# A change to a kernel

A Trainium2 kernel in raw Bass. Each change is traced through the code before it is run; then its result is given, and at the end why.

## The inputs

The reference program's inputs, by name, type and shape:

~~~text
x: float32 [8, 1024, 128]
adj: float32 [8, 1024, 1024]
nodemask: int32 [8, 1024]
L0_gnn_W_w: float32 [128, 128]
L0_gnn_W_b: float32 [128]
L0_gnn_a_w: float32 [256]
L0_gnn_a_b: float32 []
L1_gnn_Wr1: float32 [128, 128]
L1_gnn_Wx1: float32 [128, 128]
L1_gnn_b1: float32 [128]
L1_gnn_g1: float32 [128]
L1_gnn_be1: float32 [128]
L1_gnn_Wr2: float32 [128, 128]
L1_gnn_Wx2: float32 [128, 128]
L1_gnn_b2: float32 [128]
L1_gnn_g2: float32 [128]
L1_gnn_be2: float32 [128]
L1_gnn_Wr3: float32 [128, 128]
L1_gnn_Wx3: float32 [128, 128]
L1_gnn_b3: float32 [128]
L1_gnn_g3: float32 [128]
L1_gnn_be3: float32 [128]
L1_gnn_Wl: float32 [384, 128]
L1_gnn_bl: float32 [128]
L2_gnn_weight: float32 [128, 128]
L2_gnn_bias: float32 [128]
L3_gnn_U: float32 [128, 128]
~~~

## The kernel

This version passes the check below. Parts that the changes do not touch are left out, as marked.

~~~python
import itertools
from contextlib import ExitStack
import concourse.bass as bass
from concourse import mybir
ALU = mybir.AluOpType
ACT = mybir.ActivationFunctionType
F32 = mybir.dt.float32
BF16 = mybir.dt.bfloat16
F16 = mybir.dt.float16
I32 = mybir.dt.int32
F8 = mybir.dt.float8e5
U16 = mybir.dt.uint16
AX = mybir.AxisListType.X
P = 128
HALF = 512
LN_EPS = 1e-5
# ... lines 17 to 23 stand in the diff
ROWS_OF_LAYER = {1: [(g, jb) for g in (0, 1) for jb in range(8)], 2: [(g, jb) for g in (2, 3) for jb in range(8)]}
FLAG_MAX = 0x43000000
class Shapes:
    def __init__(self, x, adj):
        self.B, self.N, self.D = x.shape
        self.NB = self.N // P
        self.T = self.B * self.NB
        self.NH = self.N // HALF
        self.HB = HALF // P
        assert self.D == P and self.B % 2 == 0 and self.N % HALF == 0
def per_pair(engine, B, body):
    if B > 2:
        with engine.Fori(0, B // 2 - 1) as g:
            for parity in range(2):
                body(g * 2 + parity, parity, False)
    for parity in range(2):
        body(B - 2 + parity, parity, parity == 1)
def block_rows(tensor3, b, nb):
    g = tensor3[b] if isinstance(b, int) else tensor3[bass.ds(b, 1)].rearrange("o m n -> (o m) n")
    return g[nb * P:(nb + 1) * P, :]
def graph(tensor3, b):
    if isinstance(b, int):
        return tensor3[b].rearrange("(t p) n -> p t n", p=P)
    return tensor3[bass.ds(b, 1)].rearrange("o (t p) n -> p (o t) n", p=P)
def tiles(tensor, b, nb):
    return tensor[:, bass.ds(b * nb, nb)] if not isinstance(b, int) else tensor[:, b * nb:(b + 1) * nb]
def along_features(col, d):
    return col.unsqueeze(2).to_broadcast([P, col.shape[1], d])
def along_tiles(row, t):
    return row.unsqueeze(1).to_broadcast([P, t, row.shape[1]])
def norm_buffers(sb, sem, tag, NB):
    return dict(stat=sb(f"{tag}_stat", [P, 3, NB], F32), part=sb(f"{tag}_part", [P, NB, 6], F32), pair=sb(f"{tag}_pair", [P, NB, 2], F32),
                mean_ready=sem(f"{tag}_mean_ready"), std_ready=sem(f"{tag}_std_ready"), scale_ready=sem(f"{tag}_scale_ready"),
                passed=sem(f"{tag}_passed"))
def norm_mean(nc, dve, x, w):
    v = nc.vector
    for t in range(x.shape[1]):
        v.bn_stats(w["part"][:, t, :], x[:, t, :])
    dve.drain()
    for t in range(x.shape[1]):
        last = v.bn_aggr(w["pair"][:, t, :], w["part"][:, t, :])
    last.then_inc(w["mean_ready"], 1)
def norm_scale(nc, dve, w, b):
    s, v = w["stat"], nc.vector
    dve.wait_ge(w["std_ready"], b + 1)
    v.reciprocal(s[:, 1, :], s[:, 0, :])
    dve.drain()
    v.scalar_tensor_tensor(s[:, 2, :], s[:, 1, :], -1.0, w["pair"][:, :, 0], ALU.mult, ALU.mult).then_inc(w["scale_ready"], 1)
# ... lines 72 to 99 left out
    def sem(self, name):
        self.sems.append(self.nc.alloc_semaphore(f"{self.tag}_{name}"))
        return self.sems[-1]
# ... lines 103 to 117 left out
def attention_phase(nc, z, A, K):
    B, N, NB, D, T = z.B, z.N, z.NB, z.D, z.T
# ... lines 120 to 124 left out
    with Scope(nc, "att") as s:
# ... lines 126 to 166 left out
        with nc.Block() as block:
# ... lines 168 to 319 left out
            def _(dve):
# ... lines 321 to 343 left out
                def finish(i, k):
# ... lines 345 to 356 left out
                    for e in range(4):
                        xs = K["X"][:, tile + e, :]
                        last = v.scalar_tensor_tensor(xs, a[:, e // 2, e % 2, 0:D], q4[:, 2, e // 2, e % 2:e % 2 + 1], xs,
                                                      ALU.mult, ALU.add)
                    dve.drain().then_inc(sums_done, 1)
                dve.wait_ge(small_loaded, 16 * 5)
                for half in range(2):
                    last = v.tensor_copy(abc[:, half, :], acol[:, half:half + 1].to_broadcast([P, P]))
                last.then_inc(abc_ready, 1)
                mean(0)
                scale(0)
                dve.wait_ge(v_done, 1)
                v.tensor_copy(av[:], pv)
                v.tensor_copy(ac[:, 0:2], pc[:, 0:2])
                dve.drain()
                v.tensor_tensor(ac[:, 0:1], ac[:, 0:1], ab[:], ALU.add)
                dve.drain()
                score_sums(0)
                mean(1)
                scale(1)
                dve.wait_ge(shapes_ready, 1)
                v.tensor_copy(K["back8"][:, N - P:N], dstep[:], saturate=False)
                v.tensor_copy(K["fore8"][:, 0:P], dfore[:], saturate=False)
                v.tensor_scalar(K["minus8"][:], K["ident16"][:], -1.0, None, ALU.mult, saturate=False)
                v.tensor_copy(K["ident8"][:], K["ident16"][:], saturate=False)
                v.tensor_scalar(K["big8"][:], K["ident16"][:], 4096.0, None, ALU.mult, saturate=False)
                v.tensor_copy(K["low8"][:], dlow[:], saturate=False)
                for i in range(B):
                    bits(i, 0)
                    bits(i, 1)
                    if i + 1 < B:
                        score_sums(i + 1)
                    if i + 2 < B:
                        mean(i + 2)
                    bits(i, 2)
                    bits(i, 3)
                    finish(i, 0)
                    if i + 2 < B:
                        scale(i + 2)
                    finish(i, 1)
                    if i == 1:
                        dve.wait_ge(mask_loaded, 16)
                        v.tensor_copy(maskf, maski[:]).then_inc(mask_ready, 1)
                dve.wait_ge(mask_turned, 1)
                v.tensor_copy(K["mask"][:], pm)
                dve.drain()
                v.tensor_tensor(K["mask2"][:], K["mask"][:], K["mask"][:], ALU.mult)
# ... lines 404 to 410 stand in the diff
    by_vector = [4, 3, 2, 1] + [0] * (NB - 4)
    first, second, third = range(0, 3), range(3, 6), range(6, 8)
    def own_pieces(nb):
        return [(lo, min(lo + HALF, N)) for lo in range(nb * P, N, HALF)]
    def far_pieces(nb):
        f0 = (nb + 1) * P
        return [(lo, min(lo + HALF, N)) for lo in range(f0, N, HALF)]
    with Scope(nc, "rem") as s:
        cand = [s.sb(f"cand{i}", [P, B, 2 * P], F16) for i in range(2)]
        final = [s.sb(f"final{i}", [P, B, 2 * P], BF16) for i in range(2)]
        entry = [s.sb(f"entry{i}", [P, B, 2 * P], BF16) for i in range(2)]
        stays = s.sb("stays", [P, B, N], F8)
        stay_stored = [s.sem(f"stay_stored{b}") for b in range(B)]
        hit = s.sb("hit", [P, B, 2 * P], BF16)
        dist = [s.sb(f"dist{i}", [P, N], F16) for i in range(TF)]
        w = s.sb("w", [P, 19, B], F32)
# ... lines 427 to 433 stand in the diff
        shift = [s.sb(f"shift{i}", [P, B], F32) for i in range(2)]
        minus1, minus4096 = s.sb("minus1", [P, 1], F32), s.sb("minus4096", [P, 1], F32)
        moved = s.sb("moved", [P, B], BF16)
        flag = s.sb("flag", [1, 1], F32)
        flag_bits = flag[:].bitcast(I32)
        ring = [s.ps(f"ring{i}", [P, 2 * HALF]) for i in range(RING)]
        pl = s.ps("pl", [P, HALF // B, B])
        pk = s.ps("pk", [P, HALF // B, B])
        minus_ready, pl_clear = s.sem("minus_ready"), s.sem("pl_clear")
        ring_ready, ring_free, cand_ready = s.sem("ring_ready"), s.sem("ring_free"), s.sem("cand_ready")
        par_ready, hit_ready, lost_ready, moved_ready, flag_sum, flag_ready = (s.sem(n) for n in (
            "par_ready", "hit_ready", "lost_ready", "moved_ready", "flag_sum", "flag_ready"))
        spar, shit, slost = s.sem("slow_par"), s.sem("slow_hit"), s.sem("slow_lost")
        far_params, far_ready, far_stay, cur_ready, pl_summed = (s.sem(n) for n in (
            "far_params", "far_ready", "far_stay", "cur_ready", "pl_summed"))
        def of_block(name, nb):
            return K[name][:].rearrange("p (b t) -> p t b", t=NB)[:, nb, :]
        def column(name, nb, b):
            return K[name][:, b * NB + nb:b * NB + nb + 1]
        def current_number(nb, b):
            return sum(B - k for k in by_vector[:nb]) + b + 1
        def own_number(nb, b):
# ... lines 456 to 461 stand in the diff
            @block.sync
            def _(sp):
                for nb in range(NB - 1):
                    n0, f0 = nb * P, (nb + 1) * P
                    for b in range(B):
                        sp.wait_ge(far_stay, nb * B + b + 1)
                        sp.dma_start(T8[:, b, nb + 1:NB, n0:f0], stays[:, b, P:N - n0].rearrange("p (m n) -> p m n", n=P))\
                            .then_inc(stay_stored[b], 16)
                for b in range(B):
                    sp.wait_ge(stay_stored[b], 16 * (NB - 1))
            @block.tensor
            def _(pe):
                t = nc.tensor
                slot = itertools.count()
                def take():
                    q = next(slot)
                    if q >= RING:
                        pe.wait_ge(ring_free, q - RING + 1)
                    return ring[q % RING]
                def add(out, lhsT, rhs):
                    return t.matmul(out, lhsT, rhs, start=False, stop=True, skip_group_check=True)
                def codes(nb, c):
                    o = take()
                    n0 = nb * P
                    for e in range(4):
                        b = 4 * c + e
                        blocks = (list(range(nb + 1, NB)) if nb >= SPLIT else [nb + 1]) + [nb]
                        for mb in blocks:
                            k = P if mb == nb else wide(nb)
                            u0 = N - P if mb == nb else N - 2 * P if mb == nb + 1 else 0
                            t.matmul(o[:, e * 2 * P:e * 2 * P + k], T8[:, b, mb, n0:n0 + P], K["back8"][:, u0:u0 + k],
                                     start=(mb == blocks[0]), stop=False)
                        t.matmul(o[:, e * 2 * P:e * 2 * P + wide(nb)], K["big8"][:], T8[:, b, nb, n0:n0 + wide(nb)], start=False, stop=False)
                        mm = t.matmul(o[:, e * 2 * P:e * 2 * P + P], K["low8"][:], K["minus8"][:], start=False, stop=True)
                    mm.then_inc(ring_ready, 1)
                def row_counts(nb):
                    for b in range(B):
                        for mb in range(nb, NB if nb >= SPLIT else nb + 2):
                            add(pl[:, nb, b:b + 1], T8[:, b, mb, nb * P:(nb + 1) * P], K["ones8"][:, 0:1])
                def row_counts_beyond(nb):
                    for b in range(B):
                        for mb in range(nb + 2, NB):
                            add(beyond_counts(nb)[:, b:b + 1], T8[:, b, mb, nb * P:(nb + 1) * P], K["ones8"][:, 0:1])
                def near_counts(nb):
                    for b in range(B):
                        add(pl[:, nb + 1, b:b + 1], T8[:, b, nb, (nb + 1) * P:(nb + 2) * P], K["ones8"][:, 0:1])
                def far_codes(nb, graphs):
                    n0, f0 = nb * P, (nb + 1) * P
                    for b in graphs:
                        if f0 < N:
                            o = take()
                        for lo, hi in far_pieces(nb):
                            for mb in range(NB - 1, lo // P - 1, -1):
                                top = min(hi, (mb + 1) * P)
                                u0 = lo - mb * P + N - P
                                mm = t.matmul(o[:, lo - f0:top - f0], T8[:, b, mb, n0:n0 + P], K["back8"][:, u0:u0 + top - lo],
                                              start=(mb == NB - 1), stop=(mb == lo // P))
                        if f0 < N:
                            mm.then_inc(ring_ready, 1)
                def current(nb, graphs):
                    for b in graphs:
                        if b >= B - by_vector[nb]:
                            continue
                        pe.wait_ge(far_stay, nb * B + b + 1)
                        n0 = nb * P
                        o = take()
                        for lo, hi in own_pieces(nb):
                            t.matmul(o[:, lo - n0:hi - n0], K["ident8"][:], T8[:, b, nb, lo:hi], start=True, stop=False)
                            mm = t.matmul(o[:, lo - n0:hi - n0], K["ident8"][:], stays[:, b, lo - n0:hi - n0], start=False, stop=True)
                        mm.then_inc(ring_ready, 1)
                def far_counts(nb, graphs):
                    for b in graphs:
                        if b >= B - by_vector[nb]:
                            pe.wait_ge(own_ready, own_number(nb, b))
                        else:
                            pe.wait_ge(cur_ready, current_number(nb, b))
                        for jb in range(nb + 2, NB):
                            add(pl[:, jb, b:b + 1], T8[:, b, nb, jb * P:(jb + 1) * P], K["ones8"][:, 0:1])
                        if nb < LOW:
                            for jb in range(LOW, NB):
                                add(pl[:, NB + jb - LOW, b:b + 1], T8[:, b, nb, jb * P:(jb + 1) * P], K["ones8"][:, 0:1])
                def lost(nb, spans, par, hits, n, done):
                    i = nb % 2
                    pe.wait_ge(par, n)
                    for h in spans:
                        sl = slice(h * P, (h + 1) * P)
                        for b in range(B):
                            t.matmul(pk[:, h, b:b + 1], final[i][:, b, sl], ev[:, b:b + 1], start=(h == 0 and b == 0), stop=False,
                                     skip_group_check=True)
                            add(pk[:, h, b:b + 1], entry[i][:, b, sl], sp_[:, b:b + 1])
                    for g in range(2):
                        pe.wait_ge(hits, 2 * n - 1 + g)
                        for h in spans:
# ... lines 555 to 597 stand in the diff
                        pe.drain().then_inc(pl_summed, 1)
                        far_codes(nb, first)
                    pe.wait_ge(flag_ready, nb + 1)
                    go = pe.value_load(flag_bits, min_val=0, max_val=FLAG_MAX)
                    with pe.If(go > 0):
                        with pe.Fori(0, SLOW) as k:
                            lost(nb, spans, spar, shit, k + 1, slost)
            @block.scalar
            def _(act):
                a = nc.scalar
                slot = itertools.count()
                cast = itertools.count()
                def take():
                    q = next(slot)
                    act.wait_ge(ring_ready, q + 1)
                    return ring[q % RING]
                def codes(nb, c):
                    if nb < SPLIT:
                        act.wait_ge(bias_ready, nb + 1)
                    o = take()
                    if nb < SPLIT:
                        for e in range(4):
                            b = 4 * c + e
                            last = a.activation(cand[nb % 2][:, b, 0:wide(nb)], o[:, e * 2 * P:e * 2 * P + wide(nb)],
                                                ACT.Identity, bias=beyond[nb % 2][:, b:b + 1])
                        last.then_inc(cand_ready, 1)
                    else:
                        a.activation(cand[nb % 2][:, 4 * c:4 * c + 4, 0:wide(nb)], o[:].rearrange("p (e k) -> p e k", e=4)[:, :, 0:wide(nb)],
                                     ACT.Identity, bias=minus4096[:, 0:1]).then_inc(cand_ready, 1)
                    act.drain().then_inc(ring_free, 1)
                def distances(nb, graphs):
                    act.wait_ge(far_params, nb + 1)
                    for b in graphs:
                        n = next(cast)
                        d = dist[n % TF]
                        if n >= TF:
                            act.wait_ge(far_stay, n - TF + 1)
                        bias = shift[nb % 2][:, b:b + 1]
                        a.activation(d[:, 0:P], cand[nb % 2][:, b, 0:P], ACT.Abs, bias=bias)
                        if nb < NB - 1:
                            o = take()
                            a.activation(d[:, P:N - nb * P], o[:, 0:N - (nb + 1) * P], ACT.Abs, bias=bias)
                            act.drain().then_inc(ring_free, 1)
                        act.drain().then_inc(far_ready, 1)
                def current(nb, graphs):
                    for b in graphs:
                        if b >= B - by_vector[nb]:
                            continue
                        o = take()
                        a.activation(T8[:, b, nb, nb * P:N], o[:, 0:N - nb * P], ACT.Relu, bias=minus1[:, 0:1], saturate=False)
                        act.drain().then_inc(ring_free, 1)
                        act.sem_inc(cur_ready, 1)
                act.wait_ge(minus_ready, 1)
                norm_root(nc, act, K, row, 0)
                for c in range(B // 4):
                    codes(0, c)
                for nb in range(NB):
                    prev = nb - 1
# ... lines 656 to 670 stand in the diff
                norm_apply(nc, act, lambda t: K["X"][:, t, :], K["h"][:], row, 0, first_h)
                distances(NB - 1, range(B))
            @block.vector
            def _(dve):
                v = nc.vector
                num, near, fhh, dn, two, od, c1, base, half, kprev, u, e1, e2, s1, a1, b1, b2, lim10, lim2 = (w[:, i] for i in range(19))
                v.memset(minus1[:], -1.0)
                v.memset(minus4096[:], -4096.0).then_inc(minus_ready, 1)
                v.memset(pl[:], 0.0).then_inc(pl_clear, 1)
                def limits(nb):
                    ok = of_block("maskok", nb)
                    v.tensor_scalar(y16[:], base, 0.5, INT16 - 0.25, ALU.mult, ALU.add)
                    v.scalar_tensor_tensor(dn, base, DENSE_ROW, ok, ALU.is_gt, ALU.mult)
                    v.scalar_tensor_tensor(two, base, 2.0, ok, ALU.is_ge, ALU.mult)
                    v.tensor_scalar(half, base, 0.5, INT16 - 0.25, ALU.mult, ALU.add)
                    v.scalar_tensor_tensor(lim10, base, -DENSE_ROW, ok, ALU.add, ALU.mult)
                    v.scalar_tensor_tensor(lim2, base, -1.0, ok, ALU.add, ALU.mult)
                    dve.drain()
                def parameters(k, ready, last):
                    count = base
                    if k is not None:
                        v.scalar_tensor_tensor(y16[:], k, -0.5, half, ALU.mult, ALU.add)
                        v.tensor_tensor(dn, k, lim10, ALU.is_lt)
                        v.tensor_tensor(two, k, lim2, ALU.is_lt)
                        v.tensor_tensor(num, base, k, ALU.subtract)
                        dve.drain()
                        count = num
                    v.scalar_tensor_tensor(od, y16[:], -2.0, count, ALU.mult, ALU.add)
                    v.scalar_tensor_tensor(c1, y16[:], 1.0, dn, ALU.add, ALU.mult)
                    v.tensor_tensor(sp_[:], two, dn, ALU.subtract)
                    if last:
                        v.tensor_scalar(fhh, y16[:], -INT16, 0.5, ALU.add, ALU.mult)
                    dve.drain()
                    v.scalar_tensor_tensor(ev[:], od, 0.5 - 2.0 * INT16, dn, ALU.is_lt, ALU.mult).then_inc(ready, 1)
                def hits(nb, k, done):
                    for b in range(B):
                        last = v.tensor_scalar(hit[:, b, 0:k], cand[nb % 2][:, b, 0:k], 1.0, c1[:, b:b + 1], ALU.add, ALU.is_equal)
                        if b % 4 == 3:
                            last.then_inc(done, 1)
                def far_parameters(nb, flagged):
                    v.tensor_tensor(u, ev[:], fhh, ALU.mult)
                    v.scalar_tensor_tensor(e1, sp_[:], 31744.0, dn, ALU.mult, ALU.add)
                    v.scalar_tensor_tensor(e2, sp_[:], 32769.0, dn, ALU.mult, ALU.add)
                    v.scalar_tensor_tensor(a1, num, 2048.0, dn, ALU.add, ALU.mult)
                    v.scalar_tensor_tensor(b1, sp_[:], 31744.0, c1, ALU.mult, ALU.add)
                    dve.drain()
                    v.tensor_tensor(near, e1, c1, ALU.subtract)
                    v.scalar_tensor_tensor(of_block("kd", nb), e2, -1.0, u, ALU.add, ALU.add)
                    v.tensor_tensor(b2, b1, u, ALU.subtract)
                    if not flagged:
                        dve.wait_ge(flag_sum, nb + 1)
                        v.tensor_reduce(flag[:], pk[0:1, 2, :], AX, ALU.max)
                        dve.drain().then_inc(flag_ready, 1)
                    dve.drain()
                    v.tensor_tensor(shift[nb % 2][:], near, u, ALU.add)
                    v.tensor_tensor(of_block("kb", nb), b2, a1, ALU.subtract)
                    if nb + 1 < SPLIT:
                        v.scalar_tensor_tensor(s1, pk[:, 1, :], 4096.0, beyond[(nb + 1) % 2][:], ALU.subtract, ALU.subtract)
                    else:
                        v.tensor_copy(s1, pk[:, 1, :])
                    dve.drain()
                def candidates(nb, h):
                    gs, i, k = slice(h * B // 2, (h + 1) * B // 2), nb % 2, wide(nb)
                    dve.wait_ge(cand_ready, 2 * nb + h + 1)
                    v.tensor_scalar(final[i][:, gs, 0:k], cand[i][:, gs, 0:k], 1024.0, None, ALU.is_equal)
                    v.tensor_scalar(entry[i][:, gs, 0:k], cand[i][:, gs, 0:k], 1024.0, None, ALU.is_ge)
                    dve.drain()
                def staying(nb, graphs):
                    n0 = nb * P
                    for b in graphs:
                        n = nb * B + b
                        d = dist[n % TF]
                        dve.wait_ge(far_ready, n + 1)
                        if nb < NB - 1:
                            if nb > 0:
                                dve.wait_ge(stay_stored[b], 16 * nb)
                                if b < B - by_vector[nb - 1]:
                                    dve.wait_ge(cur_ready, current_number(nb - 1, b))
                            if b >= B - by_vector[nb]:
                                rest = T8[:, b, nb, n0:N]
                                v.scalar_tensor_tensor(rest, d[:, 0:N - n0], column("kd", nb, b), rest, ALU.not_equal, ALU.mult,
                                                       saturate=False).then_inc(own_ready, 1)
                            v.tensor_scalar(stays[:, b, 0:N - n0], d[:, 0:N - n0], column("kd", nb, b), None,
                                            ALU.not_equal, saturate=False).then_inc(far_stay, 1)
                        else:
# ... lines 756 to 764 stand in the diff
                for nb in range(NB):
                    prev = nb - 1
                    more = nb < NB - 1
                    dve.wait_ge(pl_summed, nb + 1)
                    if nb > 0:
# ... lines 770 to 792 stand in the diff
                    with dve.If(go > 0):
                        with dve.Fori(0, SLOW) as k:
                            parameters(pk[:, 0, :], spar, True)
                            hits(nb, wide(nb), shit)
                            dve.wait_ge(slost, k + 1)
                        dve.drain()
                        far_parameters(nb, True)
                        for sm in (spar, shit, slost):
                            dve.sem_clear(sm)
                    dve.drain().then_inc(far_params, 1)
                high = K["kb"][:].rearrange("p (b t) -> p t b", t=NB)[:, LOW:NB, :]
                v.tensor_tensor(K["kbhigh"][:], high, lowcount[:], ALU.add)
                staying(NB - 1, range(B))
def turned(T8, b):
    return T8[:, b, 0:4, :].rearrange("p a n -> p (a n)").bitcast(F32)
def row_slot(T8, g, jb):
    return T8[:, 2 * g + jb // 4, 4 + jb % 4, :]
def fuse_phase(nc, z, A, K, scratch):
    B, N, NB, NH, HB, D = z.B, z.N, z.NB, z.NH, z.HB, z.D
    pieces = [(nb, hf * HALF, min((hf + 1) * HALF, (nb + 1) * P)) for nb in range(NB) for hf in range(NH)
              if hf * HALF < (nb + 1) * P]
    low0 = [sum((i + 1) * P for i in range(j)) for j in range(NB + 1)]
    NR, NM = 2, 2
    NC, CB = NB // 2, 2
    NP, NW = len(pieces), NB * NH
    ZW, AW = D + 1, 170
    T8 = K["T8"]
    adjT = K["adj"]
    with Scope(nc, "fuse") as s:
        low = s.sb("low", [P, low0[NB]], BF16)
        dist = [s.sb(f"dist{i}", [P, HALF], F16) for i in range(NR)]
        h = K["h"]
        hT = s.sb("hT", [P, N], F32)
        zz = s.sb("z", [P, NB, ZW], F32)
        o = [s.sb(f"o{i}", [P, NB, D], F32) for i in range(2)]
        junk = s.sb("junk", [P, NB, D], BF16)
        nrm = s.sb("nrm", [P, 5, NB], F32)
        prime = s.sb("prime", [P, 1], F32)
        w = norm_buffers(s.sb, s.sem, "n", NB)
        prank = [s.ps(f"prank{i}", [P, HALF]) for i in range(NR)]
        pmask = [s.ps(f"pmask{i}", [P, HALF]) for i in range(NM)]
        misc = s.ps("misc", [P, HALF])
        miscv = misc[:].rearrange("p (t d) -> p t d", d=D)
        acc = s.ps("acc", [P, 3, HALF])
        accv = acc[:, :, 0:3 * AW].rearrange("p k (e w) -> p k e w", w=AW)
        chunk_loaded = [[s.sem(f"chunk_loaded{i}_{c}") for c in range(NC)] for i in range(2)]
        stored = [s.sem(f"stored{c}") for c in range(NC)]
        rank_ready, dist_ready, dist_done, low_ready = (s.sem(n) for n in ("rank_ready", "dist_ready", "dist_done", "low_ready"))
# ... lines 841 to 865 left out
        with nc.Block() as block:
# ... lines 867 to 987 left out
            def _(act):
# ... lines 989 to 991 left out
                def distances(b, nb):
                    for q in of_block(nb):
                        _, lo, hi = pieces[q]
                        n = b * NP + q
                        act.wait_ge(rank_ready, n + 1)
                        if n >= NR:
                            act.wait_ge(dist_done, n - NR + 1)
                        tile = b * NB + nb
                        bias = K["kb"][:, tile:tile + 1] if lo == 0 else K["kbhigh"][:, nb - NB // 2, b:b + 1]
                        a.activation(dist[n % NR][:, 0:hi - lo], prank[n % NR][:, 0:hi - lo], ACT.Abs, bias=bias)
                        act.drain().then_inc(dist_ready, 1)
# ... lines 1003 to 1027 left out
                distances(0, 0)
                side_copy("turn_h", 0, 0)
                distances(0, 1)
                side_copy("turn_h", 0, 1)
                distances(0, 2)
                distances(0, 3)
                side_copy("z", 0, 0)
                for nb in range(4, NB):
                    distances(0, nb)
                for b in range(B + 1):
                    for st in range(NB):
                        if b + 1 < B:
                            distances(b + 1, st)
# ... lines 1041 to 1148 left out
def layer_phase(nc, z, A, K, scratch, layer, seq, follow):
    B, N, NB, NH, HB, D = z.B, z.N, z.NB, z.NH, z.HB, z.D
# ... lines 1151 to 1157 left out
    with Scope(nc, f"lay{layer}") as s:
# ... lines 1159 to 1183 left out
        with nc.Block() as block:
# ... lines 1185 to 1323 left out
            def _(dve):
# ... lines 1325 to 1369 left out
                def beside(i):
                    for half in range(2):
                        projected(i, half)
                    for half in range(2):
                        into_x(i, half)
                    if i + 1 < B:
                        entry(i + 1)
                batch_columns(nc, dve, K, w, layer - 1)
                entry(0)
                beside(0)
                for i in range(B + 1):
# ... lines 1381 to 1386 left out
                    else:
# ... lines 1388 to 1395 left out
                        if i + 1 < B:
                            beside(i + 1)
# ... lines 1398 to 1402 left out
def gcn_phase(nc, z, A, K, first_loaded):
    B, N, NB, NH, HB, D = z.B, z.N, z.NB, z.NH, z.HB, z.D
    with Scope(nc, "gcn") as s:
# ... lines 1406 to 1428 left out
        with nc.Block() as block:
# ... lines 1430 to 1530 left out
            def _(dve):
                v = nc.vector
                def self_loops(b):
                    adjacency_there(dve, b)
                    for jb in range(NB):
                        own = adjT[b % 2][:, jb, jb * P:(jb + 1) * P]
                        last = v.tensor_tensor(own, own, K["ident"][:], ALU.add)
# ... lines 1538 to 1622 left out
    B, N, NB, NH, HB, D = z.B, z.N, z.NB, z.NH, z.HB, z.D
# ... lines 1624 to 1763 left out
def build_program(nc, A, out):
    z = Shapes(A["x"], A["adj_rows"])
    B, N, D, T = z.B, z.N, z.D, z.T
    scratch = {"keptT": nc.dram_tensor("keptT", (B, N, N), F32, kind="Internal").ap()}
    with ExitStack() as ctx:
# ... lines 1769 to 1789 left out
        with ExitStack() as codes:
            resident("ones8", [P, 4], F8, codes)
            resident("ident8", [P, P], F8, codes)
            resident("low8", [P, P], F8, codes)
            resident("big8", [P, P], F8, codes)
            resident("back8", [P, N], F8, codes)
# ... lines 1796 to 1831 left out
~~~

## The check

Each version is built for the chip and then run in the instruction-level simulator with its race detector on. The run must end, and the outputs must be finite and agree with the reference within bounds. A version can fail by a data race, a semaphore race, a deadlock, NaN or inf, wrong values, a read of memory that it has not written, or a refusal by the build. The simulator fills memory that was never written with NaN and refuses most reads of bytes that still belong to an earlier tile.

## Change 1, to the kernel above

~~~diff
--- before.py
+++ after.py
@@ -17,7 +17,7 @@
 BN_EPS = 1e-5
 NORM_EPS = 1e-12
 DENSE_ROW = 10.0
-FAST_ROUNDS = 4
+FAST_ROUNDS = (2, 4, 4, 3, 3, 4, 4, 3)
 INT16 = 1024.0
 (V_B1, V_B2, V_B3, V_BL, V_BIAS2) = range(5)
 NVEC = 5
@@ -404,7 +404,7 @@
                 v.tensor_scalar(K["maskok"][:], K["mask"][:], 0.0, None, ALU.not_equal)
 def removal_phase(nc, z, A, K):
     B, N, NB = z.B, z.N, z.NB
-    R, SLOW, RING, TF = FAST_ROUNDS, P, 3, 5
+    SLOW, RING, TF = P, 3, 5
     T8 = K["T8"]
     SPLIT = 4
     LOW = NB // 2
@@ -427,7 +427,7 @@
         y16 = s.sb("y16", [P, B], F16)
         lowcount = s.sb("lowcount", [P, LOW, B], F32)
         beyond = [s.sb(f"beyond{i}", [P, B], F32) for i in range(2)]
-        bias_ready, own_ready = s.sem("bias_ready"), s.sem("own_ready")
+        bias_ready, own_ready, beyond_counted = s.sem("bias_ready"), s.sem("own_ready"), s.sem("beyond_counted")
         row = norm_buffers(s.sb, s.sem, "n", NB)
         first_h = s.sem("first_h")
         ev, sp_ = s.sb("ev", [P, B], BF16), s.sb("sparse", [P, B], BF16)
@@ -456,6 +456,10 @@
             return sum(by_vector[:nb]) + b - (B - by_vector[nb]) + 1
         def beyond_counts(nb):
             return pl[:, 16 + nb, :]
+        def rounds_up_to(nb, k):
+            return sum(FAST_ROUNDS[:nb]) + k + 1
+        def few(nb):
+            return FAST_ROUNDS[nb] < 4
         def wide(nb):
             return 2 * P if nb < NB - 1 else P
         with nc.Block() as block:
@@ -555,43 +559,56 @@
                             for b in range(4 * g, 4 * g + 4):
                                 mm = add(pk[:, h, b:b + 1], hit[:, b, h * P:(h + 1) * P], K["ones16"][:, 0:1])
                     mm.then_inc(done, 1)
+                def beside(nb, j):
+                    prev, more = nb - 1, nb < NB - 1
+                    if j == 0:
+                        if more:
+                            near_counts(nb)
+                            row_counts(nb + 1)
+                        if nb + 2 < SPLIT:
+                            row_counts_beyond(nb + 2)
+                        if nb > 0:
+                            far_codes(prev, second)
+                            far_codes(prev, third)
+                    if j == 1:
+                        if more and nb > 0:
+                            codes(nb + 1, 0)
+                            if few(nb):
+                                codes(nb + 1, 1)
+                        if nb > 0:
+                            current(prev, first)
+                    if j == 2:
+                        if more and not few(nb):
+                            codes(nb + 1, 1)
+                        if nb > 0:
+                            current(prev, second)
+                            far_counts(prev, first)
+                    if j == 3:
+                        if nb > 0:
+                            current(prev, third)
+                            far_counts(prev, second)
                 pe.wait_ge(pl_clear, 1)
                 row_counts_beyond(0)
+                pe.drain().then_inc(beyond_counted, 1)
+                for c in range(B // 4):
+                    codes(0, c)
                 row_counts(0)
                 row_counts_beyond(1)
                 pe.drain().then_inc(pl_summed, 1)
                 for c in range(B // 4):
-                    codes(0, c)
+                    codes(1, c)
                 for nb in range(NB):
                     prev = nb - 1
                     more = nb < NB - 1
                     spans = range(2) if more else range(1)
-                    for k in range(R):
-                        lost(nb, spans if k == R - 1 else range(1), par_ready, hit_ready, nb * R + k + 1, lost_ready)
-                        if k == 0:
-                            if more:
-                                near_counts(nb)
-                                row_counts(nb + 1)
-                            if nb + 2 < SPLIT:
-                                row_counts_beyond(nb + 2)
-                            if nb > 0:
-                                far_codes(prev, second)
-                                current(prev, first)
-                        if k == 1:
-                            if more:
-                                codes(nb + 1, 0)
-                            if nb > 0:
-                                far_codes(prev, third)
-                                current(prev, second)
-                                far_counts(prev, first)
-                        if k == 2:
-                            if more:
-                                codes(nb + 1, 1)
-                            if nb > 0:
-                                current(prev, third)
-                                far_counts(prev, second)
+                    for k in range(FAST_ROUNDS[nb]):
+                        final_round = k == FAST_ROUNDS[nb] - 1
+                        lost(nb, spans if final_round else range(1), par_ready, hit_ready, rounds_up_to(nb, k), lost_ready)
+                        for j in range(k, 3 if final_round else k + 1):
+                            beside(nb, j)
                     pe.wait_ge(moved_ready, nb + 1)
                     add(pk[0:1, 2, :], K["ones16"][:, 0:1], moved[:]).then_inc(flag_sum, 1)
+                    beside(nb, 3)
                     if nb > 0:
                         far_counts(prev, third)
                     if more:
@@ -656,15 +673,17 @@
                     more = nb < NB - 1
                     if nb > 0:
                         distances(prev, second)
-                        current(prev, first)
+                        distances(prev, third)
                     if more:
                         codes(nb + 1, 0)
+                        if few(nb):
+                            codes(nb + 1, 1)
                     if nb > 0:
-                        distances(prev, third)
-                        current(prev, second)
-                    if more:
+                        current(prev, first)
+                    if more and not few(nb):
                         codes(nb + 1, 1)
                     if nb > 0:
+                        current(prev, second)
                         current(prev, third)
                     if more:
                         distances(nb, first)
@@ -756,9 +775,11 @@
                             diag = T8[:, b, nb, n0:N]
                             v.scalar_tensor_tensor(diag, d[:, 0:P], column("kd", nb, b), diag, ALU.not_equal, ALU.mult, saturate=False)\
                                 .then_inc(far_stay, 1)
-                dve.wait_ge(pl_summed, 1)
+                dve.wait_ge(beyond_counted, 1)
                 v.tensor_scalar(beyond[0][:], beyond_counts(0), -4096.0, None, ALU.add).then_inc(bias_ready, 1)
                 norm_mean(nc, dve, K["X"][:, 0:NB, :], row)
+                dve.wait_ge(pl_summed, 1)
+                v.tensor_scalar(beyond[1][:], beyond_counts(1), -4096.0, None, ALU.add).then_inc(bias_ready, 1)
                 norm_scale(nc, dve, row, 0)
                 for h in range(2):
                     candidates(0, h)
@@ -770,23 +791,24 @@
                         v.tensor_tensor(base, pl[:, nb, :], s1, ALU.subtract)
                     else:
                         v.scalar_tensor_tensor(base, pl[:, 0, :], 4096.0, beyond[0][:], ALU.add, ALU.add)
-                    if nb + 1 < SPLIT:
+                    if 0 < nb and nb + 1 < SPLIT:
                         v.tensor_scalar(beyond[(nb + 1) % 2][:], beyond_counts(nb + 1), -4096.0, None, ALU.add).then_inc(bias_ready, 1)
                     if nb == LOW + 1:
                         v.tensor_copy(lowcount[:], pl[:, NB:NB + LOW, :])
                     dve.drain()
                     limits(nb)
-                    for k in range(R):
-                        if k == R - 1:
+                    for k in range(FAST_ROUNDS[nb]):
+                        final_round = k == FAST_ROUNDS[nb] - 1
+                        if final_round:
                             v.tensor_copy(kprev, pk[:, 0, :])
-                        parameters(pk[:, 0, :] if k else None, par_ready, k == R - 1)
-                        hits(nb, wide(nb) if k == R - 1 else P, hit_ready)
+                        parameters(pk[:, 0, :] if k else None, par_ready, final_round)
+                        hits(nb, wide(nb) if final_round else P, hit_ready)
                         if nb > 0 and k < 3:
                             staying(prev, (first, second, third)[k])
-                        if k == R - 1 and more:
+                        if final_round and more:
                             candidates(nb + 1, 0)
                             candidates(nb + 1, 1)
-                        dve.wait_ge(lost_ready, nb * R + k + 1)
+                        dve.wait_ge(lost_ready, rounds_up_to(nb, k))
                     v.tensor_tensor(moved[:], pk[:, 0, :], kprev, ALU.not_equal).then_inc(moved_ready, 1)
                     far_parameters(nb, False)
                     go = dve.value_load(flag_bits, min_val=0, max_val=FLAG_MAX)
~~~

### Trace

1. Hunks in order.
- `FAST_ROUNDS` becomes the tuple (2, 4, 4, 3, 3, 4, 4, 3), and `R` goes.
- Semaphore `beyond_counted` is new.
- `rounds_up_to` and `few` are new helpers.
- PE: `beside(nb, j)` replaces the inline k blocks. `codes(0, c)` moves before `row_counts(0)`, and `codes(1, c)` moves before the loop. This touches `ring`, `pl` and T8 reads.
- ACT: `distances(prev, third)` moves ahead of `codes(nb + 1, 0)`. `codes(nb + 1, 1)` moves earlier when `few(nb)`.
- DVE: it waits on `beyond_counted` for `beyond[0]`. `beyond[1]` is written before the loop, and the loop write is restricted to `0 < nb`.
- DVE: round counts go through `rounds_up_to`.

2. Round counters. `rounds_up_to` gives 1, 2 for nb=0; 3 to 6 for nb=1; 7 to 10 for nb=2; 11 to 13 for nb=3; and 25 to 27 for nb=7. Both PE and DVE use it. DVE increments `par_ready` once and `hit_ready` twice per round. PE waits on n, then on 2n-1 and 2n, and increments `lost_ready` once. The counts agree.

3. Does the two-round block still have a previous count? At nb=0, k=1 is final, and `v.tensor_copy(kprev, pk[:, 0, :])` reads what round k=0 left, after `lost_ready` 1. `moved` compares that with the second result. If they differ, the flag opens the slow path of 128 rounds, so fewer fast rounds change time and not the fixed point. In that path DVE clears its three semaphores only after `slost` 128, when PE has passed its last waits on the other two. Closed.

4. Is every `staying` group still issued? It runs for k=0, 1, 2 when nb > 0. The shortest such block has three rounds (nb=3, 4, 7), so `third` comes at k=2. The two-round block is nb=0, which has no prev. Closed by `if nb > 0 and k < 3`.

5. Is each `beside` job issued once? For nb=0, k=0 gives j=0 and k=1 gives `range(1, 3)`, j=1 and 2. For nb=1, k=3 gives `range(3, 3)`, which is empty. For nb=3, k=2 gives j=2. j=3 follows `flag_sum` in all cases. `codes(1, ...)` is not repeated at nb=0: j=1 asks `nb > 0`, and j=2 asks `not few(0)`, which is false.

6. Ring order must match between PE and ACT.
- Start, PE: codes 00, 01, 10, 11, then far(0, first). ACT: codes 00, 01, and in iteration 0 codes 10, 11 (`few(0)`), then distances(0, first).
- nb=1, PE: far second, far third, codes 20, current first, codes 21, current second, current third, far(1, first). ACT has the same list.
- nb=3, PE: far second, third, codes 40, 41, current first, second, third. ACT takes the `few` branch and matches.
- nb=7: far second and third only, with `by_vector[6]` at 0 giving current for all eight graphs on both sides.
Slots agree throughout.

7. Does DVE's final round wait for codes that PE issues too late? `candidates(nb + 1, 1)` stands before the `lost_ready` wait. With four rounds, codes(·,1) is issued at j=2, after round k=2, ahead of the final round. With three it is issued at j=1, after k=1. With two it is issued before the loop. DVE has supplied parameters and hits for those rounds already. No cycle.

8. Does the early `distances(prev, third)` on ACT block? Graph 6 waits `far_stay` prev*8+2 and graph 7 waits prev*8+3. Both come from `staying(prev, first)` at k=0, which precedes DVE's first `lost_ready` wait of that block. That call needs `far_ready` of `first`, produced at the end of the ACT iteration before, and `stay_stored` and `cur_ready` from earlier work. On PE, far(prev, third) reuses slots freed by graphs 3 and 4, whose waits reach only prev*8. `codes(nb + 1, 0)` needs graph 5 freed, with wait prev*8+1. All are reachable.

9. `far_codes(nb, first)` before the `flag_ready` wait: three slots are taken, each needing only items before them freed, and ACT frees those before waiting on `far_params`. At nb=0, q=4, 5, 6 need frees 2, 3, 4, which are the code items. Closed. `codes(1, 1)` is q=3 and needs one free, `codes(0, 0)` on ACT, which waits `bias_ready` 1.

10. Start-up chain. DVE: `beyond_counted`, `beyond[0]`, `norm_mean`, `pl_summed`, `beyond[1]`, `norm_scale`. ACT: `norm_root` needs the mean, then codes 0 need `bias_ready` 1 and codes 1 need 2. PE reaches `pl_summed` with ring slots 0 and 1 only, so it needs no free. No cycle.

11. Bias values. `bias_ready` is 1 and 2 before the loop, 3 at nb=1 (`beyond[0]` for block 2) and 4 at nb=2 (`beyond[1]` for block 3). ACT waits nb+1. `row_counts_beyond(2)` is in beside(0,0), before `pl_summed` 2; `(3)` is in beside(1,0), before 3. Overwriting `beyond[0]` at nb=1 follows `candidates(0, ...)`, and `beyond[1]` at nb=2 follows `candidates(1, ...)`, each of which waited for ACT's reads. The reads in `far_parameters` are by DVE, and `dve.drain()` stands between them and the writes of `beyond`. Closed.

12. T8 and cand hazards. `codes(1)` reads T8 blocks 1 and 2 at columns 128 to 383; the removal of block 0 writes row 0 and columns 0 to 127, so the move changes no value. `cand[(nb+1)%2]` was last read by `distances(prev, ...)`; `third` now precedes every code write on ACT, which the Trainium skill's ScalarE queue rule and the drains order. Far codes read the columns that SP later overwrites, but `ring_ready`, `far_ready` and `far_stay` stand between.

13. Late far counts. far_counts(prev, second) now follows `flag_sum`, yet precedes `pe.drain().then_inc(pl_summed, 1)`. The copy of `lowcount` at nb=5 waits `pl_summed` 6, after far counts of block 3. DVE meanwhile reads `pk`, another bank.

14. The `pl` bank at start-up. `pl` is 64 × 8 × 4 = 2048 bytes, one bank. After `beyond_counted`, DVE reads `pl[:, 16, :]`. PE continues with codes 0 and then `row_counts(0)` writes `pl[:, 0, :]`, followed by `pl[:, 17, :]`, and no semaphore makes it wait for that read. The bytes differ, so this is no byte race. By the Trainium skill's PSUM page, a TensorE write and a VectorE read of one bank × quadrant at the same time collide.

15. Can they meet in time? DVE is idle at the wait, having finished the `pl` memset that PE itself waited for. Its read is 8 elements. PE first runs 2 × 4 × 4 = 32 matmuls into `ring`: per graph four of 128 or 256 columns, with no ring wait. At the cold rate of N/1.2 ns that is over 4 µs, far longer than the read. The accesses are separated by time and not by a semaphore. A detector working on bytes or on real overlap is quiet; one asking for order per bank would report it. The other reads of `pl` come before `par_ready`, on which PE waits.

16. Weighing. Counts, ring order, slots and deadlock chains close. The riskiest new access is the read of `beyond_counts(0)` beside the unordered `row_counts(0)`. Its bytes are disjoint, and the bytes read are closed by `pe.drain().then_inc(beyond_counted, 1)`; the 32 matmuls keep the bank accesses apart. The forecast is a pass, with a bank conflict report as the main risk.

Verdict before the run: it passes the check (chance of passing: 64 in 100).

### Result

The version failed with a data race.

~~~text
PsumBankConflict: PSUM bank conflict (core 0): PE WRITE(rem_pl) and the earlier DVE READ(rem_pl) both use PSUM bank 6, partitions 0-31, and nothing orders them: the earlier instruction is DVE instruction #443 and engine PE is only synchronized with DVE instructions through #442.
Prior Instruction I-5667 : DVE TensorScalarPtr wait:S[rem_beyond_counted]>=1 out=[dt.float32@rem_beyond0_set:[[8, 128], [1, 8]]] in=[dt.float32@rem_pl_set+128:[[512, 128], [1, 8]], -4096] op0=AluOpType.add reverse0=False op1=AluOpType.bypass reverse1=False apply_transpose=False is_tensor_scalar_addr=False is_scalar_tensor_tensor=False is_tensor_tensor_scan=False negate_second_output=False  update:S[rem_bias_ready]++1
Current Instruction I-2026 :  PE Matmult out=[dt.float32@rem_pl_set:[[512, 128], [1, 1]]] in=[dt.float8e5@k_ones8_set:[[4, 128], [1, 1]], dt.float8e5@k_T8_set:[[65536, 128], [1, 128]]] start_tensor_calc=False stop_tensor_calc=True tile_size=(128, 128) tile_position=(0, 0) 
~~~

## Trying a fix

Step 14 found this fault. DVE instruction #443, reading `rem_pl_set+128`, is `beyond_counts(0)`; PE, ordered only through #442, writes `pl[:, 0, :]` in the same bank 6. Step 15's time gap orders nothing. PE needs a wait on that read, placed after `codes(0, c)` to keep the early codes.

~~~diff
--- before.py
+++ after.py
@@ -593,4 +593,5 @@
                 for c in range(B // 4):
                     codes(0, c)
+                pe.wait_ge(bias_ready, 1)
                 row_counts(0)
                 row_counts_beyond(1)
~~~

`bias_ready` 1 is attached to the very read, so both count groups follow it. DVE reaches that read after `beyond_counted` alone, so the wait closes no cycle. The second increment needs `pl_summed` 1, which PE posts after the wait, so the count is unambiguous. The read for `beyond[1]` precedes `par_ready` 1, on which PE waits before its next write to `pl`. The remaining risk is a second fault in the reordered later blocks, which this report hid. Chance of passing: 85 in 100.

The patched version passed the check.

The patched version passed the check; it was not run on a chip. In this run the check met no second fault behind the first. The patch cures the fault: PE's wait is on the increment attached to the read itself. It gives up only the freedom of `row_counts(0)` and `row_counts_beyond(1)` to start before that read is done. `codes(0, c)` still runs ahead of them, and the round counts and reordering stay.

## Why change 1 failed

The deciding rule is in the message, and the Trainium skill's PSUM page agrees: guard by bank × quadrant, not by address.

On a chip a simultaneous access raises `PSUM_COLLISION` and can corrupt the read. The 32 intervening matmuls make overlap unlikely, but no wait excludes it. Not run.

Before the change, DVE waited for `pl_summed`, incremented after these row counts. PE's next `pl` writes followed `lost`, which waits on `par_ready`, incremented after the reads.

The trace in hindsight. Step 14 found the exact pair and the missing order. Step 15 then dismissed it: "The accesses are separated by time and not by a semaphore." It let a time gap count as order, though it granted that a detector "asking for order per bank would report it". The PSUM page that step 14 cites asks for a semaphore guard by bank × quadrant, which was enough to forecast this bank conflict.

Step 16 repeated the error with "the 32 matmuls keep the bank accesses apart". Its closing of counts, ring order, slots and deadlock chains agrees with the pass of the patched version.

To carry over. When a change lets an engine read part of a PSUM tile earlier, look for a semaphore from that read to the next TensorE write anywhere in the same bank and quadrant. Disjoint columns and intervening work do not supply that order.
